# Contiguous DMA layouts for the streamed weights and for the spilled x1 rows, with the x1 reload split per chunk

A Trainium2 kernel in raw Bass, reviewed for correctness before it was run.

## The reference

~~~python
import numpy as np
import jax
import jax.numpy as jnp
def _softmax(x, axis=-1):
    return jax.nn.softmax(x, axis=axis)
def _gelu(x):
    return jax.nn.gelu(x, approximate=True)
def _silu(x):
    return jax.nn.silu(x)
def _sigmoid(x):
    return jax.nn.sigmoid(x)
def _layernorm(x, axis=-1, eps=1e-05):
    m = jnp.mean(x, axis=axis, keepdims=True)
    v = jnp.var(x, axis=axis, keepdims=True)
    return (x - m) / jnp.sqrt(v + eps)
def _scatter_add(tgt, idx, src, axis=0):
    return tgt.at[idx].add(src)
def _segment_sum(src, seg, n):
    return jax.ops.segment_sum(src, seg, n)
kernel_name = 'mk_seq_postln_d1_jaxref_r8_73ab13'
def setup_inputs(seed: int=0):
    np.random.seed(seed)
    _w = jnp.asarray
    def _L0_attn_setup():
        import jax, jax.numpy as jnp
        import numpy as np
        HIDDEN = 256
        KEY = 256
        EPS = 1e-05
        key = jax.random.key(seed)
        k1, k2, k3 = jax.random.split(key, 3)
        B, S = (4, 256)
        x = jax.random.normal(k1, (B, S, HIDDEN), dtype=jnp.float32)
        bq = 1.0 / np.sqrt(HIDDEN)
        qkv = jax.random.uniform(k2, (HIDDEN, KEY * 3), minval=-bq, maxval=bq, dtype=jnp.float32)
        bo = 1.0 / np.sqrt(KEY)
        o_proj = jax.random.uniform(k3, (KEY, HIDDEN), minval=-bo, maxval=bo, dtype=jnp.float32)
        gamma = jnp.ones((HIDDEN,), dtype=jnp.float32)
        beta = jnp.zeros((HIDDEN,), dtype=jnp.float32)
        return {'x': x, 'qkv': qkv, 'o_proj': o_proj, 'gamma': gamma, 'beta': beta}
    _L0_attn_in = _L0_attn_setup()
    def _L0_ffn_setup():
        import jax, jax.numpy as jnp
        import numpy as np
        import math
        B, S, D = (2, 256, 256)
        H, HD = (16, 128)
        E, I = (4, 256)
        TOP_K = 2
        ROPE_THETA = 10000.0
        def _layernorm(x, w, b):
            mu = jnp.mean(x, axis=-1, keepdims=True)
            var = jnp.mean(jnp.square(x - mu), axis=-1, keepdims=True)
            return (x - mu) * jax.lax.rsqrt(var + 1e-05) * w + b
        def _rotate_half(x):
            x1, x2 = jnp.split(x, 2, axis=-1)
            return jnp.concatenate((-x2, x1), axis=-1)
        def _attention(h, wq, bq, wk, bk, wv, bv, wo, bo):
            b, s, _ = h.shape
            q = (h @ wq + bq).reshape(b, s, H, HD).transpose(0, 2, 1, 3)
            k = (h @ wk + bk).reshape(b, s, H, HD).transpose(0, 2, 1, 3)
            v = (h @ wv + bv).reshape(b, s, H, HD).transpose(0, 2, 1, 3)
            inv_freq = 1.0 / ROPE_THETA ** (jnp.arange(0, HD, 2, dtype=jnp.float32) / HD)
            freqs = jnp.arange(s, dtype=jnp.float32)[:, None] * inv_freq[None, :]
            emb = jnp.concatenate((freqs, freqs), axis=-1)
            cos = jnp.cos(emb)[None, None]
            sin = jnp.sin(emb)[None, None]
            q = q * cos + _rotate_half(q) * sin
            k = k * cos + _rotate_half(k) * sin
            scores = jnp.einsum('bhqd,bhkd->bhqk', q, k) / math.sqrt(HD)
            causal = jnp.tril(jnp.ones((s, s), bool))
            scores = jnp.where(causal[None, None], scores, jnp.finfo(jnp.float32).min)
            probs = jax.nn.softmax(scores.astype(jnp.float32), axis=-1).astype(q.dtype)
            out = jnp.einsum('bhqk,bhkd->bhqd', probs, v)
            out = out.transpose(0, 2, 1, 3).reshape(b, s, H * HD)
            return out @ wo + bo
        def _moe(h, w_gate, we1, be1, we2, be2):
            b, s, d = h.shape
            x = h.reshape(-1, d)
            t = x.shape[0]
            raw = jax.nn.softmax(x @ w_gate, axis=-1)
            top_vals, top_idx = jax.lax.top_k(raw, TOP_K)
            w = jax.nn.softmax(top_vals, axis=-1)
            comb = jnp.zeros((t, E), x.dtype).at[jnp.arange(t)[:, None], top_idx].add(w)
            hmid = jax.nn.gelu(jnp.einsum('td,edi->tei', x, we1) + be1[None], approximate=False)
            eout = jnp.einsum('tei,eid->ted', hmid, we2) + be2[None]
            out = jnp.einsum('te,ted->td', comb, eout)
            return out.reshape(b, s, d)
        key = jax.random.key(seed)
        ks = jax.random.split(key, 20)
        s = 0.02
        p = {'hidden_states': jax.random.normal(ks[0], (B, S, D), jnp.float32), 'wq': jax.random.normal(ks[1], (D, H * HD), jnp.float32) * s, 'bq': jnp.zeros((H * HD,), jnp.float32), 'wk': jax.random.normal(ks[2], (D, H * HD), jnp.float32) * s, 'bk': jnp.zeros((H * HD,), jnp.float32), 'wv': jax.random.normal(ks[3], (D, H * HD), jnp.float32) * s, 'bv': jnp.zeros((H * HD,), jnp.float32), 'wo': jax.random.normal(ks[4], (H * HD, D), jnp.float32) * s, 'bo': jnp.zeros((D,), jnp.float32), 'ln1_w': jnp.ones((D,), jnp.float32), 'ln1_b': jnp.zeros((D,), jnp.float32), 'ln2_w': jnp.ones((D,), jnp.float32), 'ln2_b': jnp.zeros((D,), jnp.float32), 'w_gate': jax.random.normal(ks[5], (D, E), jnp.float32) * s, 'we1': jax.random.normal(ks[6], (E, D, I), jnp.float32) * s, 'be1': jnp.zeros((E, I), jnp.float32), 'we2': jax.random.normal(ks[7], (E, I, D), jnp.float32) * s, 'be2': jnp.zeros((E, D), jnp.float32)}
        return p
    _L0_ffn_in = _L0_ffn_setup()
    _d = {'L0_attn_x': _L0_attn_in['x'], 'L0_attn_qkv': _L0_attn_in['qkv'], 'L0_attn_o_proj': _L0_attn_in['o_proj'], 'L0_attn_gamma': _L0_attn_in['gamma'], 'L0_attn_beta': _L0_attn_in['beta'], 'L0_ffn_wq': _L0_ffn_in['wq'], 'L0_ffn_bq': _L0_ffn_in['bq'], 'L0_ffn_wk': _L0_ffn_in['wk'], 'L0_ffn_bk': _L0_ffn_in['bk'], 'L0_ffn_wv': _L0_ffn_in['wv'], 'L0_ffn_bv': _L0_ffn_in['bv'], 'L0_ffn_wo': _L0_ffn_in['wo'], 'L0_ffn_bo': _L0_ffn_in['bo'], 'L0_ffn_ln1_w': _L0_ffn_in['ln1_w'], 'L0_ffn_ln1_b': _L0_ffn_in['ln1_b'], 'L0_ffn_ln2_w': _L0_ffn_in['ln2_w'], 'L0_ffn_ln2_b': _L0_ffn_in['ln2_b'], 'L0_ffn_w_gate': _L0_ffn_in['w_gate'], 'L0_ffn_we1': _L0_ffn_in['we1'], 'L0_ffn_be1': _L0_ffn_in['be1'], 'L0_ffn_we2': _L0_ffn_in['we2'], 'L0_ffn_be2': _L0_ffn_in['be2']}
    _x0 = _d['L0_attn_x']
    _d['L0_attn_x'] = jax.random.normal(jax.random.fold_in(jax.random.key(seed), 1), (2, 1024, 256), dtype=_x0.dtype)
    del _x0
    return _d
def reference(L0_attn_x, L0_attn_qkv, L0_attn_o_proj, L0_attn_gamma, L0_attn_beta, L0_ffn_wq, L0_ffn_bq, L0_ffn_wk, L0_ffn_bk, L0_ffn_wv, L0_ffn_bv, L0_ffn_wo, L0_ffn_bo, L0_ffn_ln1_w, L0_ffn_ln1_b, L0_ffn_ln2_w, L0_ffn_ln2_b, L0_ffn_w_gate, L0_ffn_we1, L0_ffn_be1, L0_ffn_we2, L0_ffn_be2):
    def _L0_attn_ref(x, qkv, o_proj, gamma, beta):
        import jax, jax.numpy as jnp
        import numpy as np
        HIDDEN = 256
        KEY = 256
        EPS = 1e-05
        residual = x
        mu = jnp.mean(x, axis=-1, keepdims=True)
        var = jnp.mean((x - mu) ** 2, axis=-1, keepdims=True)
        x_norm = (x - mu) / jnp.sqrt(var + EPS) * gamma + beta
        q = x_norm @ qkv[:, :KEY]
        k = x_norm @ qkv[:, KEY:2 * KEY]
        v = x_norm @ qkv[:, 2 * KEY:]
        scale = 1.0 / jnp.sqrt(jnp.float32(KEY))
        scores = jnp.einsum('bsk,btk->bst', q, k) * scale
        S_len = x.shape[1]
        causal = jnp.tril(jnp.ones((S_len, S_len), dtype=bool))
        scores = jnp.where(causal[None], scores, -jnp.inf)
        attn = jax.nn.softmax(scores, axis=-1)
        out = attn @ v
        out = out @ o_proj
        return out + residual
    def _L0_ffn_ref(hidden_states, wq, bq, wk, bk, wv, bv, wo, bo, ln1_w, ln1_b, ln2_w, ln2_b, w_gate, we1, be1, we2, be2):
        import jax, jax.numpy as jnp
        import numpy as np
        import math
        B, S, D = (2, 256, 256)
        H, HD = (16, 128)
        E, I = (4, 256)
        TOP_K = 2
        ROPE_THETA = 10000.0
        def _layernorm(x, w, b):
            mu = jnp.mean(x, axis=-1, keepdims=True)
            var = jnp.mean(jnp.square(x - mu), axis=-1, keepdims=True)
            return (x - mu) * jax.lax.rsqrt(var + 1e-05) * w + b
        def _rotate_half(x):
            x1, x2 = jnp.split(x, 2, axis=-1)
            return jnp.concatenate((-x2, x1), axis=-1)
        def _attention(h, wq, bq, wk, bk, wv, bv, wo, bo):
            b, s, _ = h.shape
            q = (h @ wq + bq).reshape(b, s, H, HD).transpose(0, 2, 1, 3)
            k = (h @ wk + bk).reshape(b, s, H, HD).transpose(0, 2, 1, 3)
            v = (h @ wv + bv).reshape(b, s, H, HD).transpose(0, 2, 1, 3)
            inv_freq = 1.0 / ROPE_THETA ** (jnp.arange(0, HD, 2, dtype=jnp.float32) / HD)
            freqs = jnp.arange(s, dtype=jnp.float32)[:, None] * inv_freq[None, :]
            emb = jnp.concatenate((freqs, freqs), axis=-1)
            cos = jnp.cos(emb)[None, None]
            sin = jnp.sin(emb)[None, None]
            q = q * cos + _rotate_half(q) * sin
            k = k * cos + _rotate_half(k) * sin
            scores = jnp.einsum('bhqd,bhkd->bhqk', q, k) / math.sqrt(HD)
            causal = jnp.tril(jnp.ones((s, s), bool))
            scores = jnp.where(causal[None, None], scores, jnp.finfo(jnp.float32).min)
            probs = jax.nn.softmax(scores.astype(jnp.float32), axis=-1).astype(q.dtype)
            out = jnp.einsum('bhqk,bhkd->bhqd', probs, v)
            out = out.transpose(0, 2, 1, 3).reshape(b, s, H * HD)
            return out @ wo + bo
        def _moe(h, w_gate, we1, be1, we2, be2):
            b, s, d = h.shape
            x = h.reshape(-1, d)
            t = x.shape[0]
            raw = jax.nn.softmax(x @ w_gate, axis=-1)
            top_vals, top_idx = jax.lax.top_k(raw, TOP_K)
            w = jax.nn.softmax(top_vals, axis=-1)
            comb = jnp.zeros((t, E), x.dtype).at[jnp.arange(t)[:, None], top_idx].add(w)
            hmid = jax.nn.gelu(jnp.einsum('td,edi->tei', x, we1) + be1[None], approximate=False)
            eout = jnp.einsum('tei,eid->ted', hmid, we2) + be2[None]
            out = jnp.einsum('te,ted->td', comb, eout)
            return out.reshape(b, s, d)
        a = _attention(_layernorm(hidden_states, ln1_w, ln1_b), wq, bq, wk, bk, wv, bv, wo, bo)
        h = hidden_states + a
        m = _moe(_layernorm(h, ln2_w, ln2_b), w_gate, we1, be1, we2, be2)
        return h + m
    x = L0_attn_x
    x = _layernorm(x + _L0_attn_ref(x, L0_attn_qkv, L0_attn_o_proj, L0_attn_gamma, L0_attn_beta), axis=-1)
    x = _layernorm(x + _L0_ffn_ref(x, L0_ffn_wq, L0_ffn_bq, L0_ffn_wk, L0_ffn_bk, L0_ffn_wv, L0_ffn_bv, L0_ffn_wo, L0_ffn_bo, L0_ffn_ln1_w, L0_ffn_ln1_b, L0_ffn_ln2_w, L0_ffn_ln2_b, L0_ffn_w_gate, L0_ffn_we1, L0_ffn_be1, L0_ffn_we2, L0_ffn_be2), axis=-1)
    return x
_drawn_inputs = setup_inputs
def setup_inputs(seed=0):
    import zlib
    import numpy as np
    out = dict(_drawn_inputs(seed))
    spreads = {'L0_attn_gamma': (1.0, 0.6),
     'L0_attn_beta': (0.0, 0.542),
     'L0_ffn_bq': (0.0, 0.8),
     'L0_ffn_bk': (0.0, 0.8),
     'L0_ffn_bv': (0.0, 0.1),
     'L0_ffn_bo': (0.0, 0.1),
     'L0_ffn_ln1_w': (1.0, 0.6),
     'L0_ffn_ln1_b': (0.0, 0.531),
     'L0_ffn_ln2_w': (1.0, 0.6),
     'L0_ffn_ln2_b': (0.0, 0.8),
     'L0_ffn_be1': (0.0, 0.8),
     'L0_ffn_be2': (0.0, 0.284)}
    factors = {'L0_ffn_wq': 8.0, 'L0_ffn_wk': 8.0, 'L0_ffn_wv': 2.768, 'L0_ffn_we1': 2.771}
    for name, (base, spread) in spreads.items():
        noise = np.random.default_rng([zlib.crc32(name.encode()), seed]).standard_normal(out[name].shape)
        drawn = base * np.exp(spread * noise) if base else spread * noise
        out[name] = jnp.asarray(drawn.astype(out[name].dtype))
    for name, factor in factors.items():
        out[name] = (out[name] * factor).astype(out[name].dtype)
    return out
~~~

## The kernel before

This version passed the check below.

Parts that the change does not touch are left out, as marked.

~~~python
from contextlib import ExitStack
import numpy as np
import concourse.bass as bass
from concourse import mybir
F32 = mybir.dt.float32
F32R = mybir.dt.float32r
BF16 = mybir.dt.bfloat16
ALU = mybir.AluOpType
ACT = mybir.ActivationFunctionType
AX = mybir.AxisListType
P = 128
BATCH, T, D = 2, 1024, 256
NT = T // P
KD = D // P
HEADS, HD = 16, 128
PAIRS = HEADS // 2
EXPERTS, INNER = 4, 256
EPS = 1e-5
CH = 512
NC = T // CH
TC = CH // P
MASKED = -1e30
ABOVE_ALL = 3e38
S1_SCALE = 1.0 / 16.0
ROOT_SCALE = float(HD ** -0.25)
THETA = 10000.0
UNITS = 2 + BATCH * HEADS
LAST = UNITS - 1
HEAD_UNITS = range(2, UNITS)
# ... lines 30 to 43 left out
VALUES = values_of(LAST) + 1
QK_JC = ((0, 0), (1, 0), (0, 1), (1, 1))
TG = [[i + 1] if i < 4 else [4, i - 3] for i in range(NT)]
LN_VECTORS = (0, 0, 1, 1, 2, 2)
LN_JOBS = 6
END_JOB = 6
LAST_EXPERT = (BATCH - 1, NC * EXPERTS - 1)
SCALED = (3, 2)
TAIL = ((0, 1), (2,), (3,))
VEC_ROWS = 68
class Event:
    def __init__(self, sem, order, step=1):
        self.sem, self.step, self.signalled = sem, step, 0
        self.place = {key: n for n, key in enumerate(order)}
    def at(self, *key):
        return (self.place[key] + 1) * self.step
    def up(self, *key):
        assert self.place[key] == self.signalled, key
        self.signalled += 1
        return self.step
class Steps:
    def __init__(self, sem):
        self.sem, self.n = sem, 0
    def next(self):
        self.n += 1
        return self.n
def build(nc, A):
    with ExitStack() as ctx:
        def sb(name, shape, dt=F32):
            return ctx.enter_context(nc.sbuf_tensor(name, shape, dt))
        def sem(name):
            return ctx.enter_context(nc.semaphore(name))
        def event(name, order, step=1):
            return Event(sem(name), list(order), step)
        spill = nc.dram_tensor("x1_rows", (BATCH, T, D), F32).ap()
        ps_s = ctx.enter_context(nc.psum_tensor("ps_s", [P, 4, CH], F32))
        ps_t = ctx.enter_context(nc.psum_tensor("ps_t", [P, 2, CH], F32))
        ps_m = ctx.enter_context(nc.psum_tensor("ps_m", [P, 2, CH], F32))
        ident = sb("ident", [P, P])
        causal = sb("causal", [P, T], BF16)
        minus_half = sb("minus_half", [P, 2 * TC])
        zero = sb("zero", [P, 1])
        held = sb("held", [P, 1])
        rope = sb("rope", [P, 2, T])
        cos_t, sin_t = rope[:, 0, :], rope[:, 1, :]
        x1_back = rope[:, :, :].rearrange("p a (t d) -> p (a t) d", d=D)
        vec = sb("vec", [P, VEC_ROWS])
        ln_w = vec[:, 0:6].rearrange("p (m k) -> p m k", k=KD)
        ln_b = vec[:, 6:12].rearrange("p (m k) -> p m k", k=KD)
        be1 = vec[:, 12:20].rearrange("p (e i) -> p e i", i=2)
        bv = vec[:, 20:36]
        w_gate = sb("w_gate", [P, KD, EXPERTS])
        bqk = sb("bqk", [P, 2, HEADS])
        bo = sb("bo", [P, D])
        bv_sum = sb("bv_sum", [P, D])
# ... lines 99 to 101 left out
        bob = sb("bob", [P, 1, D])
        hT_hi = sb("hT_hi", [P, BATCH, KD, T], F32R)
        hT_lo = sb("hT_lo", [P, BATCH, KD, T], F32R)
        acc = sb("acc", [P, BATCH, NT, D])
        qk_hi = sb("qk_hi", [P, 2, 2, T], F32R)
        qk_lo = sb("qk_lo", [P, 2, 2, T], F32R)
        v_hi = sb("v_hi", [P, 2, NT, D], F32R)
        v_lo = sb("v_lo", [P, 2, NT, D], F32R)
        pT_hi = sb("pT_hi", [P, NT, CH], F32R)
        pT_lo = sb("pT_lo", [P, NT, CH], F32R)
        oT_hi = sb("oT_hi", [P, CH], F32R)
        oT_lo = sb("oT_lo", [P, CH], F32R)
        prob_s = sb("prob_s", [P, 10 * P])
        prob_b = sb("prob_b", [P, 2, T])
        nothing = prob_b[:, 0, 0:P]
        out_st = prob_b[:, :, :].rearrange("p a (t d) -> p (a t) d", d=D)
        work = sb("work", [P, 7, CH])
        qb, qs, qc = work[:, 0:2, :], work[:, 2:4, :], work[:, 4:7, :]
        gelu = work[:, 0:2, :]
        be2 = work[:, 4:6, :].rearrange("p a (e n) -> p (a e) n", n=D)
        attn_st = work[:, 0:4, :]
        wst = sb("wst", [P, 2, CH])
        wqk_st = wst[:, 0, :].rearrange("p (j k n) -> p j k n", j=2, k=KD)
        wv_st = wst[:, 1, :].rearrange("p (k n) -> p k n", k=KD)
        wo_st = sb("wo_st", [P, D])
        wqk_hi = sb("wqk_hi", [P, 2, 2, KD, HD], F32R)
        wqk_lo = sb("wqk_lo", [P, 2, 2, KD, HD], F32R)
        wv_hi = sb("wv_hi", [P, KD, D], F32R)
        wv_lo = sb("wv_lo", [P, KD, D], F32R)
        wo_hi = sb("wo_hi", [P, 2, D], F32R)
        wo_lo = sb("wo_lo", [P, 2, D], F32R)
        rows = sb("rows", [P, TC, D])
        hf = sb("hf", [P, KD, CH])
        stats = sb("stats", [P, NC, TC, 6])
        mv = sb("mv", [P, NC, TC, 2])
        var = sb("var", [P, NC, 2, TC])
        recip = sb("recip", [P, NC, TC])
        rstd = sb("rstd", [P, NC, 2, TC])
        nmr = sb("nmr", [P, NC, TC])
        nmax = sb("nmax", [P, 2, NT])
        rsum = sb("rsum", [P, 2, NT])
        rinv = sb("rinv", [P, 2, NT])
        logit = sb("logit", [P, NT, EXPERTS])
        prob4 = sb("prob4", [P, NT, EXPERTS])
        beats = sb("beats", [P, NT, EXPERTS, EXPERTS])
        rank = sb("rank", [P, NT, EXPERTS])
        is1 = sb("is1", [P, NT, EXPERTS])
        is2 = sb("is2", [P, NT, EXPERTS])
        g1 = sb("g1", [P, NT, 1])
        g2 = sb("g2", [P, NT, 1])
        g3 = sb("g3", [P, NT, 1])
        g4 = sb("g4", [P, NT, 1])
        e21 = sb("e21", [P, NT, 1])
        comb = sb("comb", [P, BATCH, NT, EXPERTS])
        heads4 = [(u, x) for u in HEAD_UNITS for x in range(4)]
        all4 = [(u, x) for u in range(UNITS) for x in range(4)]
        tiles8 = [(u, i) for u in range(UNITS) for i in range(NT)]
        t_groups = [(u, i, j) for u in range(UNITS) for i in range(NT) for j in range(len(TG[i]))]
        outs2 = [(u, c) for u in HEAD_UNITS for c in range(NC)]
        outs4 = [(u, c, g) for u in HEAD_UNITS for c in range(NC) for g in range(2)]
        first4 = [(u, c, g) for u in range(2) for c in range(NC) for g in range(2)]
        v_groups = [(s, g) for s in range(VALUES) for g in range(4)]
        jobs = [(job, c) for job in range(END_JOB + BATCH) for c in range(NC)][:-1]
        ln_tiles = [(job, c, k) for job in range(LN_JOBS) for c in range(NC) for k in range(KD)]
        later = [key for key in ln_tiles if key[0] >= 1]
        pair_halves = [(p, h) for p in range(PAIRS) for h in range(2)]
        chunks = [(b, c) for b in range(BATCH) for c in range(NC)]
        mids = [(b, n) for b in range(BATCH) for n in range(16)]
        we_pieces = [(m, e) for m in (2, 1) for e in range(EXPERTS)]
        const_done = sem("const_done")
        nothing_done = sem("nothing_done")
        x_ld = {(b, c, g): sem(f"x_ld_{b}{c}{g}") for b, c in chunks for g in range(2)}
        bo_ld = sem("bo_ld")
        w_attn_ld = [sem(f"w_attn_ld_{m}") for m in range(2)]
# ... lines 176 to 189 left out
        ln_links = Steps(sem("ln_links"))
        ln_var = event("ln_var", jobs)
        ln_rstd = event("ln_rstd", jobs)
        ln_nmr = event("ln_nmr", [key for key in jobs if key[0] >= 5])
        ln_x1 = event("ln_x1", [(*key, t) for key in jobs if key[0] in (2, 3) for t in range(TC)])
        rows_dve = event("rows_dve", [(*key, t) for key in jobs if key[0] in (0, 1, 4) for t in range(TC)])
        rows_act = event("rows_act", [(*key, t) for key in jobs if key[0] in (2, 3, 5) for t in range(TC)])
        tail_var = [sem(f"tail_var_{g}") for g in range(len(TAIL))]
        tail_rstd = [sem(f"tail_rstd_{g}") for g in range(len(TAIL))]
        tail_rows_done = [sem(f"tail_rows_done_{g}") for g in range(len(TAIL))]
        rows_end = event("rows_end", [(*key, t) for key in jobs if key[0] >= END_JOB for t in range(TC)])
        ln_mm = event("ln_mm", ln_tiles)
        ln_f = event("ln_f", ln_tiles)
        hT_lo_dve = event("hT_lo_dve", ln_tiles[:4])
        hT_hi_act = event("hT_hi_act", later)
        hT_lo_pool = event("hT_lo_pool", later)
        doubled = event("doubled", chunks)
        spilled = {key: sem(f"spilled_{key[0]}{key[1]}") for key in chunks}
        x1_ld = event("x1_ld", [(b,) for b in range(BATCH)], 16)
        x1_added = event("x1_added", chunks)
        bob_mm = sem("bob_mm")
        bv_links = Steps(sem("bv_links"))
        bv_added = event("bv_added", pair_halves)
        bv_hi_done = sem("bv_hi_done")
        bv_lo_done = sem("bv_lo_done")
        bob_done = sem("bob_done")
        bob_added = event("bob_added", chunks)
        wqk_ld = event("wqk_ld", pair_halves, 32)
        wqk_hi_done = event("wqk_hi_done", pair_halves)
        wqk_lo_done = event("wqk_lo_done", pair_halves)
        wv_ld = event("wv_ld", [(p,) for p in range(PAIRS)], 16)
        wv_hi_done = event("wv_hi_done", [(p,) for p in range(PAIRS)])
        wv_lo_done = event("wv_lo_done", [(p,) for p in range(PAIRS)])
        wo_ld = event("wo_ld", pair_halves, 16)
        wo_hi_done = event("wo_hi_done", pair_halves)
        wo_lo_done = event("wo_lo_done", pair_halves)
        qk_mm = event("qk_mm", all4)
        first_hi = event("first_hi", all4[:8])
        first_lo = event("first_lo", all4[:8])
        qb_done = event("qb_done", heads4)
        swapped = [event(f"swapped_{s}", [(u, x) for u, x in heads4 if x % 2 == s], 32) for s in range(2)]
        sin_done = event("sin_done", heads4)
        cos_done = event("cos_done", heads4)
        rope_done = event("rope_done", heads4)
        qk_hi_done = event("qk_hi_done", heads4)
        qk_lo_done = event("qk_lo_done", heads4)
# ... lines 236 to 247 left out
        o_lo = event("o_lo", outs2)
        rinv_done = event("rinv_done", [(u, c) for u in range(UNITS) for c in range(NC)])
        wo_mm = event("wo_mm", outs4)
        acc_done = event("acc_done", first4 + outs4)
        we_ld = [event(f"we_ld_{s}", [(m, e) for m, e in we_pieces if e % 2 == s], 16) for s in range(2)]
        we_hi = event("we_hi", we_pieces)
        we_lo = event("we_lo", we_pieces)
        gate_mm = event("gate_mm", chunks)
        gate_got = event("gate_got", chunks)
        gate_links = Steps(sem("gate_links"))
        gate_in = event("gate_in", [(b, n) for b in range(BATCH) for n in range(2)])
        gate_exp = event("gate_exp", [(b, n) for b in range(BATCH) for n in range(2)])
        gated = event("gated", [(b,) for b in range(BATCH)])
        mid_mm = event("mid_mm", mids)
        gelu_done = event("gelu_done", mids)
# ... lines 263 to 273 left out
        tail_stored = sem("tail_stored")
        stored = [event(f"stored_{c}", [(b,) for b in range(BATCH)], 32) for c in range(NC)]
        def flat(x):
            return x.rearrange("p a n -> p (a n)")
        def rows_event(job):
# ... lines 279 to 302 left out
        def t_bank(u, i, j):
            return ps_t[:, t_mm.place[u, i, j] % 2, :]
        def tiles_of(c):
            return slice(TC * c, TC * (c + 1))
        scaled = prob_s[:, 0:T]
# ... lines 308 to 312 left out
        def we1_part(n, e, k):
            return flat((qk_hi, qk_lo)[n][:, 0])[:, (2 * e + k) * INNER:(2 * e + k + 1) * INNER]
        def we2_part(n, e, k):
            return (v_hi, v_lo)[n][:, 0, 2 * e + k, :]
# ... lines 317 to 335 left out
        def _(pe):
# ... lines 337 to 359 left out
            def product(out, lhs, rhs, first, last):
                for k, (x, y) in enumerate(((0, 0), (0, 1), (1, 0))):
                    ins = pe.matmul(out, lhs[x], rhs[y], start=first and k == 0, stop=last and k == 2)
                return ins
# ... lines 364 to 487 left out
            def transposes(u, i):
                pe.wait_ge(exp_done.sem, exp_done.at(u, i))
                for j, size in enumerate(TG[i]):
                    m = t_mm.place[u, i, j]
                    if m >= 2:
# ... lines 493 to 511 left out
            def outputs(u, c):
# ... lines 513 to 517 left out
                for j in range(tiles):
# ... lines 519 to 521 left out
                    slot = j + (4 if c == 0 else 0)
                    vals = slice(h * HD, (h + 1) * HD)
                    last = product(out[:, off:CH], (v_hi[:, s, j, vals], v_lo[:, s, j, vals]),
                                   (pT_hi[:, slot, off:CH], pT_lo[:, slot, off:CH]), j == 0, j == tiles - 1)
# ... lines 526 to 543 left out
            def gate_logits(b, c):
# ... lines 545 to 548 left out
                for t in range(TC):
                    for k in range(KD):
                        last = pe.matmul(out[:, t * EXPERTS:(t + 1) * EXPERTS], hf[:, k, t * P:(t + 1) * P],
                                         w_gate[:, k, :], start=(k == 0), stop=(k == KD - 1))
                last.then_inc(gate_mm.sem, gate_mm.up(b, c))
            def expert_in(b, u):
                c, e = u // EXPERTS, u % EXPERTS
                if e == 0:
                    await_hT(4 + b, c)
# ... lines 558 to 566 left out
            def expert_out(b, u):
                e = u % EXPERTS
                if b == 0 and u < EXPERTS:
                    pe.wait_ge(we_lo.sem, we_lo.at(2, e))
                if (b, u) != LAST_EXPERT:
# ... lines 572 to 859 left out
        def _(act):
# ... lines 861 to 866 left out
            def high_bias_row():
                act.wait_ge(bv_added.sem, bv_added.at(PAIRS - 1, 1))
                act.activation(bv_hi[:, :], bv_sum[:, :], ACT.Copy).then_inc(bv_hi_done, 1)
            def high_fold(m):
# ... lines 871 to 977 left out
            def high_qk_weights(p, h):
                act.wait_ge(wqk_ld.sem, wqk_ld.at(p, h))
                if p:
                    act.wait_ge(qk_mm.sem, qk_mm.at(unit_of(p - 1, 1, h), 3))
                act.activation(wqk_hi[:, h].rearrange("p j k n -> p (j k n)"), wst[:, 0, :], ACT.Copy,
                               scale=ROOT_SCALE).then_inc(wqk_hi_done.sem, wqk_hi_done.up(p, h))
            def high_v_weights(p):
                act.wait_ge(wv_ld.sem, wv_ld.at(p))
                act.wait_ge(v_mm.sem, v_mm.at(2 * p + 1, 3))
                act.activation(flat(wv_hi[:, :, :]), wst[:, 1, :],
# ... lines 988 to 1017 left out
            def high_expert(m, e):
                act.wait_ge(we_ld[e % 2].sem, we_ld[e % 2].at(m, e))
                if e == 0:
                    if m == 2:
                        act.wait_ge(pv_mm.sem, pv_mm.at(LAST - 2, 1))
                    else:
                        act.wait_ge(s_mm.sem, s_mm.at(LAST - 1, NT - 1))
                act.activation(we_dst(m, e, 0), wst[:, e % 2, :], ACT.Copy).then_inc(we_hi.sem, we_hi.up(m, e))
            def gelu_mid(b, n):
                act.wait_ge(mid_mm.sem, mid_mm.at(b, n))
# ... lines 1028 to 1031 left out
                act.activation(gelu[:, n % 2, :], m_bank("mid", b, n), ACT.Gelu,
                               bias=be1[:, n // 2 % EXPERTS, n % 2:n % 2 + 1]).then_inc(gelu_done.sem, gelu_done.up(b, n))
            def high_mid(b, n):
                u = n // 2
# ... lines 1036 to 1372 left out
        def _(dve):
# ... lines 1374 to 1376 left out
            def low_fold(m):
                dve.wait_ge(fold_hi[m], 1)
                hi, lo = (wo_hi, wo_lo) if m == 3 else (wv_hi, wv_lo)
                dve.scalar_tensor_tensor(flat(lo[:, :, :]), m_bank("fold", m), S1_SCALE if m == 3 else 1.0,
                                         flat(hi[:, :, :]).bitcast(F32), ALU.mult, ALU.subtract).then_inc(fold_lo[m], 1)
            def half_stats(g):
                dve.wait_ge(x_ld[0, 0, g], 16)
# ... lines 1384 to 1559 left out
            def invert(u, c):
                dve.wait_ge(exp_done.sem, exp_done.at(u, TC * c + TC - 1))
                dve.reciprocal(rinv[:, u % 2, tiles_of(c)], rsum[:, u % 2, tiles_of(c)]).then_inc(
                    rinv_done.sem, rinv_done.up(u, c))
            def accumulate(u, c, g):
# ... lines 1565 to 1571 left out
                else:
                    before = same_rows_before(u)
                    if before is None:
                        dve.wait_ge(ln_x1.sem, ln_x1.at(2 + b, c, 2 * g + 1))
                        dve.wait_ge(spilled[b, c], 16)
                    else:
                        dve.wait_ge(acc_done.sem, acc_done.at(before, c, g))
                    dve.wait_ge(wo_mm.sem, wo_mm.at(u, c, g))
                    src = m_bank("wo", u, c, g)
                for t in range(2):
                    tile = TC * c + 2 * g + t
                    last = dve.scalar_tensor_tensor(acc[:, b, tile, :], src[:, t * D:(t + 1) * D],
                                                    rinv[:, u % 2, tile:tile + 1], acc[:, b, tile, :], ALU.mult, ALU.add)
                last.then_inc(acc_done.sem, acc_done.up(u, c, g))
            def gate_copy(b, c):
                dve.wait_ge(gate_mm.sem, gate_mm.at(b, c))
                dve.tensor_copy(logit[:, tiles_of(c), :], m_bank("gate", b, c)[:, 0:TC * EXPERTS].rearrange(
                    "p (t e) -> p t e", e=EXPERTS)).then_inc(gate_got.sem, gate_got.up(b, c))
            def gating_1(b):
                wide = [P, NT, EXPERTS]
                dve.wait_ge(gate_got.sem, gate_got.at(b, 1))
                link(dve.tensor_reduce(g1[:, :, :], logit[:, :, :], AX.X, ALU.max), gate_links)
                dve.tensor_tensor(logit[:, :, :], logit[:, :, :], g1[:, :, :].to_broadcast(wide),
                                  ALU.subtract).then_inc(gate_in.sem, gate_in.up(b, 0))
            def gating_2(b):
                wide = [P, NT, EXPERTS]
                dve.wait_ge(gate_exp.sem, gate_exp.at(b, 0))
                link(dve.tensor_reduce(g2[:, :, :], prob4[:, :, :], AX.X, ALU.add), gate_links)
                link(dve.reciprocal(g3[:, :, :], g2[:, :, :]), gate_links)
                link(dve.tensor_tensor(prob4[:, :, :], prob4[:, :, :], g3[:, :, :].to_broadcast(wide), ALU.mult), gate_links)
                for a in range(EXPERTS):
                    if a:
                        last = dve.tensor_tensor(beats[:, :, 0:a, a], prob4[:, :, a:a + 1].to_broadcast([P, NT, a]),
                                                 prob4[:, :, 0:a], ALU.is_gt)
                    if a + 1 < EXPERTS:
                        last = dve.tensor_tensor(beats[:, :, a + 1:, a],
                                                 prob4[:, :, a:a + 1].to_broadcast([P, NT, EXPERTS - 1 - a]),
                                                 prob4[:, :, a + 1:], ALU.is_ge)
                link(last, gate_links)
# ... lines 1611 to 1618 left out
            def gating_3(b):
                wide = [P, NT, EXPERTS]
                dve.wait_ge(gate_exp.sem, gate_exp.at(b, 1))
                link(dve.tensor_scalar(g2[:, :, :], e21[:, :, :], 1.0, None, ALU.add), gate_links)
# ... lines 1623 to 1627 left out
            def mix_tile(t):
                b, (c, e) = LAST_EXPERT[0], (NC - 1, EXPERTS - 1)
                if t == 2:
                    dve.wait_ge(tile_mm, 1)
# ... lines 1632 to 1636 left out
                tile = TC * c + t
                ins = dve.scalar_tensor_tensor(acc[:, b, tile, :], out,
                                               comb[:, b, tile, e:e + 1], acc[:, b, tile, :], ALU.mult, ALU.add)
                if t == 2:
                    ins.then_inc(tile_mixed, 1)
                else:
                    ins.then_inc(mixed.sem, mixed.up(b, 15))
            def mix(b, u, g):
                c, e, n = u // EXPERTS, u % EXPERTS, 2 * u + g
                bank = ps_s[:, n % 4, :]
                dve.wait_ge(out_mm.sem, out_mm.at(b, n))
                if (b, c) != (BATCH - 1, NC - 1) or e not in SCALED:
                    if n == 0 and b == 0:
                        dve.wait_ge(be2_ld, 16)
                    halves = bank.rearrange("p (t d) -> p t d", d=D)
                    link(dve.tensor_tensor(halves, halves, be2[:, e:e + 1, :].to_broadcast([P, 2, D]), ALU.add), mix_links)
                if e == 0:
                    dve.wait_ge(gated.sem, gated.at(b))
                    dve.wait_ge(x1_added.sem, x1_added.at(b, c))
                    if c and b:
                        dve.wait_ge(bias_added.sem, bias_added.at(SCALED[-1]))
                else:
                    dve.wait_ge(mixed.sem, mixed.at(b, n - 2))
                for t in range(2):
                    tile = TC * c + 2 * g + t
                    last = dve.scalar_tensor_tensor(acc[:, b, tile, :], bank[:, t * D:(t + 1) * D],
                                                    comb[:, b, tile, e:e + 1], acc[:, b, tile, :], ALU.mult, ALU.add)
                last.then_inc(mixed.sem, mixed.up(b, n))
            def start():
# ... lines 1666 to 1985 left out
        def _(pool):
# ... lines 1987 to 2001 left out
            def ln_power(job, c):
# ... lines 2003 to 2008 left out
                n = 2 if job in (2, 3) else 1
                pool.tensor_tensor(flat(rstd[:, c, 0:n, :]), flat(var[:, c, 0:n, :]), minus_half[:, 0:n * TC],
                                   ALU.pow).then_inc(ln_rstd.sem, ln_rstd.up(job, c))
            def half_power(g):
# ... lines 2013 to 2034 left out
            def low_v_weights(p):
                pool.wait_ge(wv_hi_done.sem, wv_hi_done.at(p))
                pool.tensor_tensor(flat(wv_lo[:, :, :]), wst[:, 1, :], flat(wv_hi[:, :, :]).bitcast(F32),
                                   ALU.subtract).then_inc(wv_lo_done.sem, wv_lo_done.up(p))
            def low_o_weights(p, h):
# ... lines 2040 to 2055 left out
                cols = slice(c * CH, (c + 1) * CH)
                pool.wait_ge(qk_hi_done.sem, qk_hi_done.at(u, x))
                pool.tensor_tensor(qk_lo[:, u % 2, j, cols], qc[:, ring3(u, x), :], qk_hi[:, u % 2, j, cols].bitcast(F32),
                                   ALU.subtract).then_inc(qk_lo_done.sem, qk_lo_done.up(u, x))
            def low_expert(m, e):
                pool.wait_ge(we_hi.sem, we_hi.at(m, e))
                pool.tensor_tensor(we_dst(m, e, 1), wst[:, e % 2, :], we_dst(m, e, 0).bitcast(F32),
                                   ALU.subtract).then_inc(we_lo.sem, we_lo.up(m, e))
            def add_row(b, c):
                if b == 0 and c == 0:
                    pool.wait_ge(bob_done, 1)
                pool.wait_ge(acc_done.sem, acc_done.at(unit_of(PAIRS - 1, b, 1), c, 1))
                x = acc[:, b, tiles_of(c), :]
                pool.tensor_tensor(x, x, bob[:, :, :].to_broadcast([P, TC, D]),
                                   ALU.add).then_inc(bob_added.sem, bob_added.up(b, c))
            def add_x1(b, c):
                ready = rows_event(4 + b)
                pool.wait_ge(ready.sem, ready.at(4 + b, c, TC - 1))
                pool.wait_ge(x1_ld.sem, x1_ld.at(b))
                if (b, c) == (0, 0):
                    pool.wait_ge(gate_in.sem, gate_in.at(0, 1))
                x = flat(acc[:, b, tiles_of(c), :])
                pool.tensor_tensor(x, x, flat(x1_back[:, tiles_of(c), :]),
                                   ALU.add).then_inc(x1_added.sem, x1_added.up(b, c))
            def add_scaled(e):
                b, c = LAST_EXPERT[0], NC - 1
                pool.wait_ge(bias_scaled.sem, bias_scaled.at(e))
                if e == SCALED[0]:
                    pool.wait_ge(x1_added.sem, x1_added.at(b, c))
                else:
                    pool.wait_ge(bias_added.sem, bias_added.at(SCALED[0]))
                x = flat(acc[:, b, tiles_of(c), :])
                pool.tensor_tensor(x, x, scaled, ALU.add).then_inc(bias_added.sem, bias_added.up(e))
            def low_mid(b, n):
                pool.wait_ge(mid_hi_done.sem, mid_hi_done.at(b, n))
                u = n // 2
                pool.tensor_tensor(mid_part(1, u, n % 2), gelu[:, n % 2, :], mid_part(0, u, n % 2).bitcast(F32),
# ... lines 2093 to 2241 left out
            ends()
        @block.sync
        def _(sp):
            def load_x(b, c):
                for g in range(2):
                    part = slice(TC * c + 2 * g, TC * c + 2 * g + 2)
                    sp.dma_start(acc[:, b, part, :], A["x_tiles"][b, c, :, 2 * g:2 * g + 2, :]).then_inc(x_ld[b, c, g], 16)
            def load_half(g):
                part = slice(2 * g, 2 * g + 2)
                sp.dma_start(acc[:, 0, part, :], A["x_tiles"][0, 0, :, part, :]).then_inc(x_ld[0, 0, g], 16)
            def load_first():
                sp.dma_start(attn_st[:, 0:2, :], A["attn_w"][:, 0:2, :]).then_inc(w_attn_ld[0], 16)
            def load_rest():
                sp.dma_start(attn_st[:, 2:4, :], A["attn_w"][:, 2:4, :]).then_inc(w_attn_ld[1], 16)
            def load_rope():
                for dst, src in ((cos_t, A["rope_cos"]), (sin_t, A["rope_sin"])):
                    sp.dma_start(dst, src).then_inc(rope_ld, 16)
            def load_qk_weights(p, h):
                cols = slice((2 * p + h) * HD, (2 * p + h + 1) * HD)
                if (p, h) != (0, 0):
                    sp.wait_ge(wqk_lo_done.sem, wqk_lo_done.place[p, h])
                for j, name in enumerate(("wq", "wk")):
                    sp.dma_start(wqk_st[:, j], A["L0_ffn_" + name][:, cols].rearrange("(k p) n -> p k n", p=P)).then_inc(wqk_ld.sem, 16)
                wqk_ld.up(p, h)
            def load_v_weights(p):
                cols = slice(2 * p * HD, 2 * (p + 1) * HD)
                if p:
                    sp.wait_ge(wv_lo_done.sem, p)
                sp.dma_start(wv_st, A["L0_ffn_wv"][:, cols].rearrange("(k p) n -> p k n", p=P)).then_inc(wv_ld.sem, wv_ld.up(p))
            def load_o_weights(p, h):
                n = wo_ld.place[p, h]
                if n:
                    sp.wait_ge(wo_lo_done.sem, n)
                    sp.wait_ge(bv_added.sem, n)
                sp.dma_start(wo_st[:, :], A["L0_ffn_wo"][(2 * p + h) * HD:(2 * p + h + 1) * HD, :]).then_inc(wo_ld.sem, wo_ld.up(p, h))
            def swap(u, x):
                sp.wait_ge(qb_done.sem, qb_done.at(u, x))
                before = q_before(u, x, 2)
                if before:
                    sp.wait_ge(rope_done.sem, rope_done.at(*before))
                half = HD // 2
                sp.dma_start(qs[0:half, x % 2, :], qb[half:HD, x % 2, :]).then_inc(swap_of(u, x).sem, 16)
                sp.dma_start(qs[half:HD, x % 2, :], qb[0:half, x % 2, :]).then_inc(swap_of(u, x).sem, 16)
                swap_of(u, x).up(u, x)
            def dram_rows(x, b, c):
                return x[b].rearrange("(t p) d -> p t d", p=P)[:, tiles_of(c), :]
            def keep_x1(b, c):
                sp.wait_ge(ln_x1.sem, ln_x1.at(2 + b, c, TC - 1))
                sp.dma_start(dram_rows(spill, b, c), acc[:, b, tiles_of(c), :]).then_inc(spilled[b, c], 16)
            def load_x1(b):
                for c in range(NC):
                    sp.wait_ge(spilled[b, c], 16)
                if b == 0:
                    sp.wait_ge(rope_done.sem, rope_done.at(LAST, 3))
                else:
                    sp.wait_ge(x1_added.sem, x1_added.at(0, 1))
                sp.dma_start(x1_back, spill[b].rearrange("(t p) d -> p t d", p=P)).then_inc(x1_ld.sem, x1_ld.up(b))
            def load_expert(m, e):
                n = we_hi.place[m, e]
                if n >= 2:
                    sp.wait_ge(we_lo.sem, n - 1)
                else:
                    sp.wait_ge(wqk_lo_done.sem, wqk_lo_done.at(PAIRS - 1, 1))
                    sp.wait_ge(wv_lo_done.sem, wv_lo_done.at(PAIRS - 1))
                src = A["L0_ffn_we1" if m == 1 else "L0_ffn_we2"][e].rearrange("(k p) n -> p k n", p=P)
                sp.dma_start(wst[:, e % 2, :].rearrange("p (k n) -> p k n", k=KD), src).then_inc(we_ld[e % 2].sem, we_ld[e % 2].up(m, e))
            def load_be2():
                sp.wait_ge(qk_lo_done.sem, qk_lo_done.at(LAST, 3))
                sp.dma_start(flat(be2), A["L0_ffn_be2"].rearrange("e n -> (e n)").partition_broadcast(P)).then_inc(be2_ld, 16)
            def store(b, c):
                for g in range(2):
                    sp.wait_ge(rows_end.sem, rows_end.at(END_JOB + b, c, 2 * g + 1))
                    sp.dma_start(dram_rows(A["out"], b, c)[:, 2 * g:2 * g + 2, :],
                                 out_st[:, TC * c + 2 * g:TC * c + 2 * g + 2, :]).then_inc(stored[c].sem, 16)
                stored[c].up(b)
            def store_tail(g):
                b, c = LAST_EXPERT[0], NC - 1
                first, end = TAIL[g][0], TAIL[g][-1] + 1
                sp.wait_ge(tail_rows_done[g], 1)
                sp.dma_start(dram_rows(A["out"], b, c)[:, first:end, :],
                             out_st[:, TC * c + first:TC * c + end, :]).then_inc(tail_stored, 16)
            def finish():
                sp.wait_ge(stored[0].sem, stored[0].at(1))
                sp.wait_ge(stored[1].sem, stored[1].at(0))
                sp.wait_ge(tail_stored, 16 * len(TAIL))
            def load_vectors():
                sp.dma_start(bo[:, :], A["L0_ffn_bo"].partition_broadcast(P)).then_inc(bo_ld, 16)
                for k in range(KD):
                    sp.dma_start(w_gate[:, k, :], A["L0_ffn_w_gate"][k * P:(k + 1) * P, :]).then_inc(moe_ld, 16)
            def start():
                load_half(0)
# ... lines 2333 to 2359 left out
            def head(u):
                n, p, r = u + 1, pair_of(u), (u - 2) % 4
                swap(n, 0)
                if r == 0 and p + 1 < PAIRS:
                    load_qk_weights(p + 1, 0)
                    load_v_weights(p + 1)
# ... lines 2366 to 2371 left out
                if r == 3:
                    load_o_weights(p + 1, 1)
            def ends():
                swap(LAST - 1, 0)
                load_expert(2, 0)
                swap(LAST - 1, 1)
                load_expert(2, 1)
                swap(LAST - 1, 2)
                swap(LAST - 1, 3)
                swap(LAST, 0)
                load_expert(2, 3)
                load_expert(2, 2)
                swap(LAST, 1)
                swap(LAST, 2)
                swap(LAST, 3)
                load_expert(1, 0)
                load_expert(1, 1)
                load_expert(1, 2)
                load_x1(0)
                load_x1(1)
                load_expert(1, 3)
                load_be2()
                store(0, 0)
                store(0, 1)
                store(1, 0)
                store_tail(1)
                store_tail(0)
                store_tail(2)
                finish()
            start()
            for u in range(3, LAST - 2):
                head(u)
            ends()
_INS = ["L0_ffn_wq", "L0_ffn_wk", "L0_ffn_wv", "L0_ffn_wo", "L0_ffn_bo", "L0_ffn_w_gate", "L0_ffn_we1", "L0_ffn_we2",
        "L0_ffn_be2"]
_COLUMNS = ["L0_attn_gamma", "L0_ffn_ln1_w", "L0_ffn_ln2_w", "L0_attn_beta", "L0_ffn_ln1_b", "L0_ffn_ln2_b",
            "L0_ffn_be1", "L0_ffn_bv", "L0_ffn_bq", "L0_ffn_bk"]
def _by_partition(rows):
    return np.asarray(rows).reshape(-1, P, rows.shape[-1]).transpose(1, 0, 2)
def _laid_out(inputs):
    q, k, v = (np.asarray(inputs["L0_attn_qkv"])[:, m * D:(m + 1) * D].T for m in range(3))
    tiles = [_by_partition(w) for w in (q, k, v, inputs["L0_attn_o_proj"])]
    return {
        "x_tiles": np.asarray(inputs["L0_attn_x"]).reshape(BATCH, NC, TC, P, D).transpose(0, 1, 3, 2, 4),
        "attn_w": np.stack(tiles, axis=1).reshape(P, 4, KD * D),
        "vectors": np.concatenate([np.asarray(inputs[n]).reshape(-1, P) for n in _COLUMNS]).T,
    }
def _rope_tables():
    inv = (np.float32(1.0) / np.float32(THETA) ** (np.arange(0, HD, 2, dtype=np.float32) / np.float32(HD))).astype(np.float32)
    angle = np.concatenate([inv, inv])[:, None] * np.arange(T, dtype=np.float32)[None, :]
    sign = np.where(np.arange(HD) < HD // 2, -1.0, 1.0).astype(np.float32)[:, None]
    return np.cos(angle).astype(np.float32), (np.sin(angle) * sign).astype(np.float32)
def kernel(**inputs):
    import concourse.bacc as bacc
    from concourse.bass_utils import run_bass_kernel_spmd
    nc = bacc.Bacc("TRN2", target_bir_lowering=False, num_devices=1, dynamic_dma_scratch_size=1024)
    arrays, dram = {}, {}
    cos, sin = _rope_tables()
    for name, a in [(n, inputs[n]) for n in _INS] + [*_laid_out(inputs).items(), ("rope_cos", cos), ("rope_sin", sin)]:
        a = np.ascontiguousarray(a)
        arrays[f"in_{name}"] = a
        dram[name] = nc.dram_tensor(f"in_{name}", a.shape, mybir.dt.from_np(a.dtype), kind="ExternalInput").ap()
    dram["out"] = nc.dram_tensor("out_rows", (BATCH, T, D), F32, kind="ExternalOutput").ap()
# ... lines 2435 to 2438 left out
~~~

## The change

Of the weights streamed during the kernel, wq, wk, wv, we1 and we2 are rearranged on the host into `head_qk`, `pair_v`, `expert_1` and `expert_2`, so each of their loads is one DMA with one long contiguous run per partition. The DRAM spill of x1 takes the same partition-major form, `(BATCH, NC, P, TC * D)`. The reload of x1 is split from one DMA per batch into one per chunk, so `add_x1(b, c)` waits only for its own half and the next batch's half can load as soon as its slot is free.

~~~diff
--- before.py
+++ after.py
@@ -74,9 +74,9 @@
         def sem(name):
             return ctx.enter_context(nc.semaphore(name))
         def event(name, order, step=1):
             return Event(sem(name), list(order), step)
-        spill = nc.dram_tensor("x1_rows", (BATCH, T, D), F32).ap()
+        spill = nc.dram_tensor("x1_rows", (BATCH, NC, P, TC * D), F32).ap()
         ps_s = ctx.enter_context(nc.psum_tensor("ps_s", [P, 4, CH], F32))
         ps_t = ctx.enter_context(nc.psum_tensor("ps_t", [P, 2, CH], F32))
         ps_m = ctx.enter_context(nc.psum_tensor("ps_m", [P, 2, CH], F32))
         ident = sb("ident", [P, P])
@@ -121,9 +121,8 @@
         be2 = work[:, 4:6, :].rearrange("p a (e n) -> p (a e) n", n=D)
         attn_st = work[:, 0:4, :]
         wst = sb("wst", [P, 2, CH])
         wqk_st = wst[:, 0, :].rearrange("p (j k n) -> p j k n", j=2, k=KD)
-        wv_st = wst[:, 1, :].rearrange("p (k n) -> p k n", k=KD)
         wo_st = sb("wo_st", [P, D])
         wqk_hi = sb("wqk_hi", [P, 2, 2, KD, HD], F32R)
         wqk_lo = sb("wqk_lo", [P, 2, 2, KD, HD], F32R)
         wv_hi = sb("wv_hi", [P, KD, D], F32R)
@@ -204,18 +203,18 @@
         hT_hi_act = event("hT_hi_act", later)
         hT_lo_pool = event("hT_lo_pool", later)
         doubled = event("doubled", chunks)
         spilled = {key: sem(f"spilled_{key[0]}{key[1]}") for key in chunks}
-        x1_ld = event("x1_ld", [(b,) for b in range(BATCH)], 16)
+        x1_ld = event("x1_ld", chunks, 16)
         x1_added = event("x1_added", chunks)
         bob_mm = sem("bob_mm")
         bv_links = Steps(sem("bv_links"))
         bv_added = event("bv_added", pair_halves)
         bv_hi_done = sem("bv_hi_done")
         bv_lo_done = sem("bv_lo_done")
         bob_done = sem("bob_done")
         bob_added = event("bob_added", chunks)
-        wqk_ld = event("wqk_ld", pair_halves, 32)
+        wqk_ld = event("wqk_ld", pair_halves, 16)
         wqk_hi_done = event("wqk_hi_done", pair_halves)
         wqk_lo_done = event("wqk_lo_done", pair_halves)
         wv_ld = event("wv_ld", [(p,) for p in range(PAIRS)], 16)
         wv_hi_done = event("wv_hi_done", [(p,) for p in range(PAIRS)])
@@ -2070,9 +2069,9 @@
                                    ALU.add).then_inc(bob_added.sem, bob_added.up(b, c))
             def add_x1(b, c):
                 ready = rows_event(4 + b)
                 pool.wait_ge(ready.sem, ready.at(4 + b, c, TC - 1))
-                pool.wait_ge(x1_ld.sem, x1_ld.at(b))
+                pool.wait_ge(x1_ld.sem, x1_ld.at(b, c))
                 if (b, c) == (0, 0):
                     pool.wait_ge(gate_in.sem, gate_in.at(0, 1))
                 x = flat(acc[:, b, tiles_of(c), :])
                 pool.tensor_tensor(x, x, flat(x1_back[:, tiles_of(c), :]),
@@ -2256,19 +2255,15 @@
             def load_rope():
                 for dst, src in ((cos_t, A["rope_cos"]), (sin_t, A["rope_sin"])):
                     sp.dma_start(dst, src).then_inc(rope_ld, 16)
             def load_qk_weights(p, h):
-                cols = slice((2 * p + h) * HD, (2 * p + h + 1) * HD)
                 if (p, h) != (0, 0):
                     sp.wait_ge(wqk_lo_done.sem, wqk_lo_done.place[p, h])
-                for j, name in enumerate(("wq", "wk")):
-                    sp.dma_start(wqk_st[:, j], A["L0_ffn_" + name][:, cols].rearrange("(k p) n -> p k n", p=P)).then_inc(wqk_ld.sem, 16)
-                wqk_ld.up(p, h)
+                sp.dma_start(wst[:, 0, :], A["head_qk"][2 * p + h]).then_inc(wqk_ld.sem, wqk_ld.up(p, h))
             def load_v_weights(p):
-                cols = slice(2 * p * HD, 2 * (p + 1) * HD)
                 if p:
                     sp.wait_ge(wv_lo_done.sem, p)
-                sp.dma_start(wv_st, A["L0_ffn_wv"][:, cols].rearrange("(k p) n -> p k n", p=P)).then_inc(wv_ld.sem, wv_ld.up(p))
+                sp.dma_start(wst[:, 1, :], A["pair_v"][p]).then_inc(wv_ld.sem, wv_ld.up(p))
             def load_o_weights(p, h):
                 n = wo_ld.place[p, h]
                 if n:
                     sp.wait_ge(wo_lo_done.sem, n)
@@ -2286,26 +2281,25 @@
             def dram_rows(x, b, c):
                 return x[b].rearrange("(t p) d -> p t d", p=P)[:, tiles_of(c), :]
             def keep_x1(b, c):
                 sp.wait_ge(ln_x1.sem, ln_x1.at(2 + b, c, TC - 1))
-                sp.dma_start(dram_rows(spill, b, c), acc[:, b, tiles_of(c), :]).then_inc(spilled[b, c], 16)
-            def load_x1(b):
-                for c in range(NC):
-                    sp.wait_ge(spilled[b, c], 16)
+                sp.dma_start(spill[b, c], flat(acc[:, b, tiles_of(c), :])).then_inc(spilled[b, c], 16)
+            def load_x1(b, c):
+                sp.wait_ge(spilled[b, c], 16)
                 if b == 0:
                     sp.wait_ge(rope_done.sem, rope_done.at(LAST, 3))
                 else:
-                    sp.wait_ge(x1_added.sem, x1_added.at(0, 1))
-                sp.dma_start(x1_back, spill[b].rearrange("(t p) d -> p t d", p=P)).then_inc(x1_ld.sem, x1_ld.up(b))
+                    sp.wait_ge(x1_added.sem, x1_added.at(0, c))
+                sp.dma_start(flat(x1_back[:, tiles_of(c), :]), spill[b, c]).then_inc(x1_ld.sem, x1_ld.up(b, c))
             def load_expert(m, e):
                 n = we_hi.place[m, e]
                 if n >= 2:
                     sp.wait_ge(we_lo.sem, n - 1)
                 else:
                     sp.wait_ge(wqk_lo_done.sem, wqk_lo_done.at(PAIRS - 1, 1))
                     sp.wait_ge(wv_lo_done.sem, wv_lo_done.at(PAIRS - 1))
-                src = A["L0_ffn_we1" if m == 1 else "L0_ffn_we2"][e].rearrange("(k p) n -> p k n", p=P)
-                sp.dma_start(wst[:, e % 2, :].rearrange("p (k n) -> p k n", k=KD), src).then_inc(we_ld[e % 2].sem, we_ld[e % 2].up(m, e))
+                sp.dma_start(wst[:, e % 2, :], A["expert_1" if m == 1 else "expert_2"][e]).then_inc(
+                    we_ld[e % 2].sem, we_ld[e % 2].up(m, e))
             def load_be2():
                 sp.wait_ge(qk_lo_done.sem, qk_lo_done.at(LAST, 3))
                 sp.dma_start(flat(be2), A["L0_ffn_be2"].rearrange("e n -> (e n)").partition_broadcast(P)).then_inc(be2_ld, 16)
             def store(b, c):
@@ -2386,10 +2380,12 @@
                 swap(LAST, 3)
                 load_expert(1, 0)
                 load_expert(1, 1)
                 load_expert(1, 2)
-                load_x1(0)
-                load_x1(1)
+                load_x1(0, 0)
+                load_x1(0, 1)
+                load_x1(1, 0)
+                load_x1(1, 1)
                 load_expert(1, 3)
                 load_be2()
                 store(0, 0)
                 store(0, 1)
@@ -2401,18 +2397,24 @@
             start()
             for u in range(3, LAST - 2):
                 head(u)
             ends()
-_INS = ["L0_ffn_wq", "L0_ffn_wk", "L0_ffn_wv", "L0_ffn_wo", "L0_ffn_bo", "L0_ffn_w_gate", "L0_ffn_we1", "L0_ffn_we2",
-        "L0_ffn_be2"]
+_INS = ["L0_ffn_wo", "L0_ffn_bo", "L0_ffn_w_gate", "L0_ffn_be2"]
 _COLUMNS = ["L0_attn_gamma", "L0_ffn_ln1_w", "L0_ffn_ln2_w", "L0_attn_beta", "L0_ffn_ln1_b", "L0_ffn_ln2_b",
             "L0_ffn_be1", "L0_ffn_bv", "L0_ffn_bq", "L0_ffn_bk"]
 def _by_partition(rows):
     return np.asarray(rows).reshape(-1, P, rows.shape[-1]).transpose(1, 0, 2)
 def _laid_out(inputs):
     q, k, v = (np.asarray(inputs["L0_attn_qkv"])[:, m * D:(m + 1) * D].T for m in range(3))
     tiles = [_by_partition(w) for w in (q, k, v, inputs["L0_attn_o_proj"])]
+    wq, wk = (np.asarray(inputs[n]).reshape(KD, P, HEADS, HD) for n in ("L0_ffn_wq", "L0_ffn_wk"))
+    wv = np.asarray(inputs["L0_ffn_wv"]).reshape(KD, P, PAIRS, 2 * HD)
+    experts = [np.asarray(inputs[n]).reshape(EXPERTS, KD, P, D) for n in ("L0_ffn_we1", "L0_ffn_we2")]
     return {
+        "head_qk": np.stack([wq, wk]).transpose(3, 2, 0, 1, 4).reshape(HEADS, P, 2 * KD * HD),
+        "pair_v": wv.transpose(2, 1, 0, 3).reshape(PAIRS, P, KD * 2 * HD),
+        "expert_1": experts[0].transpose(0, 2, 1, 3).reshape(EXPERTS, P, KD * D),
+        "expert_2": experts[1].transpose(0, 2, 1, 3).reshape(EXPERTS, P, KD * D),
         "x_tiles": np.asarray(inputs["L0_attn_x"]).reshape(BATCH, NC, TC, P, D).transpose(0, 1, 3, 2, 4),
         "attn_w": np.stack(tiles, axis=1).reshape(P, 4, KD * D),
         "vectors": np.concatenate([np.asarray(inputs[n]).reshape(-1, P) for n in _COLUMNS]).T,
     }
~~~

## The check

The check is the build for the chip, then a run in the instruction-level simulator with its race detector on. The run must end, and the outputs must be finite and agree with the reference within bounds. The ways it can end:

A. it passes
B. a data race: two accesses to the same memory (SBUF, PSUM or DRAM) that nothing orders, a PSUM bank conflict among them
C. a semaphore race: a wait that different increments can meet, or an increment or clear that is not ordered with a wait and can change what the wait sees
D. deadlock or hang: instructions wait on each other for ever, whether the build finds the cycle, the simulator stops, or the run times out
E. NaN or inf turns up in an output or on the way
F. wrong values: finite, but they differ from the reference by more than the check allows
G. a read of memory that was never written or still holds another tile's data, or an access out of bounds
H. the build refuses the kernel: no space, an operand or instruction that the hardware rules do not allow, or a check of the builder such as low-precision accumulation
I. the chip stops the program with an error

## The review, before the run

**Host layouts.** `head_qk` stacks to [2, KD, P, HEADS, HD], and `transpose(3, 2, 0, 1, 4)` gives [HEADS, P, j, k, n]. That is the `(j k n)` order of `wqk_st`, 512 floats per partition.
- `pair_v` becomes [PAIRS, P, KD, 256], the order of the removed `wv_st`.
- `expert_1` and `expert_2` become [E, P, KD, 256], as the old `(k p) n -> p k n` gave.
- Among the shown users of slot 1, `high_v_weights` and `low_v_weights` read `wst[:, 1, :]`, so dropping `wv_st` is safe there. Values and dtypes are unchanged.

**Weight semaphores.** `wqk_ld` now has one DMA and step 16, and consumers use `.at(p, h)`. The next load waits `wqk_lo_done.place[p, h]`, so only one load is in flight. `wv_ld` keeps its guard. `we_ld` is still split by `e % 2`, and each reuse waits on `we_lo`. Safe.

**Spill.** `keep_x1` writes `spill[b, c]` as [P, 1024] from `flat(acc[:, b, tiles_of(c), :])`, and the reload uses the same order. Each reload waits for `spilled[b, c]`, which has one semaphore per chunk. RAW through DRAM is ordered.

**Reuse of `x1_back`.** Chunk 0 covers the cos table and chunk 1 the sin table. Both batch-0 loads wait `rope_done.at(LAST, 3)`. A batch-1 load into half c waits `x1_added.at(0, c)`, after Pool has read that half. WAR is ordered.

**Deadlock.** SP still reaches `load_expert(1, 3)` only after `x1_added(0, 1)`, as before. No new cycle appears. The `up` order matches `chunks`.

**`x1_ld`, the place that deserves the least trust.** It was one DMA per batch, and `load_x1(1)` waited `x1_added.at(0, 1)`. Pool reaches that only after its wait on the first load, so the two DMAs never overlapped.

Now `x1_ld = event("x1_ld", chunks, 16)` puts four DMAs on one semaphore, with targets 16, 32, 48 and 64. SP issues `load_x1(0, 0)` and `load_x1(0, 1)` back to back. The second waits only for `spilled[0, 1]` and for the `rope_done` value the first has already passed. Neither wait concerns the first DMA's completion, so both are in flight together.

Pool's `add_x1(0, 0)` waits `x1_ld >= 16`. The Trainium skill, "DMA: Bandwidth & Descriptors", says a DMA's 16 counts come from engines that finish independently, that one issuing queue does not complete in FIFO order, and that two in-flight DMAs on one semaphore can satisfy the earlier wait early. For example, 10 counts from (0, 0) plus 6 from (0, 1) make 16 while part of chunk 0 has not landed. Pool would then add stale cos values.

The same holds later:
- `load_x1(1, 0)` needs only `x1_added(0, 0)`, so its counts can help meet the 32 meant for (0, 1).
- `load_x1(1, 1)` needs only `x1_added(0, 1)`, so it can help meet the 48 meant for (1, 0).

The only waits that would separate adjacent DMAs are Pool waits that are themselves ambiguous.

The rest of the kernel avoids this pattern: `x_ld` per half, `spilled` per chunk, `swapped` and `we_ld` by parity. Where several DMAs share a count, as in `store`, the shown waits ask for the full total. `x1_ld` is now the one visible exception.

Benign timing may leave the values correct, since Pool probably reaches the wait long after both loads have landed. A race detector judges by ordering, so good timing does not close it. It could be reported as an unordered read of `x1_back`, but the direct fault is a wait that different increments can meet.

**Numerics and bounds.** Arithmetic is unchanged, and all new slices are [P, 512] or [P, 1024] on both sides.

Chances: A 13%, B 6%, C 76%, D 1%, E 0.5%, F 1%, G 1%, H 1%, I 0.5%.

Forecast: C.

## The result

The version failed with a semaphore race.

~~~text
SemaphoreRace: Pool (I-16707) waits for semaphore $156 x1_ld >= 16, which can be met by SP (I-17481) (incremented it to 16) and also by SP (I-17484) (incremented it to 32): on hardware the wait may pass after either.
~~~

## The repair

A later version passed the same check. Against the failing version:

~~~diff
--- before.py
+++ after.py
@@ -198,19 +198,19 @@
         tail_rows_done = [sem(f"tail_rows_done_{g}") for g in range(len(TAIL))]
         rows_end = event("rows_end", [(*key, t) for key in jobs if key[0] >= END_JOB for t in range(TC)])
         ln_mm = event("ln_mm", ln_tiles)
         ln_f = event("ln_f", ln_tiles)
         hT_lo_dve = event("hT_lo_dve", ln_tiles[:4])
         hT_hi_act = event("hT_hi_act", later)
         hT_lo_pool = event("hT_lo_pool", later)
         doubled = event("doubled", chunks)
         spilled = {key: sem(f"spilled_{key[0]}{key[1]}") for key in chunks}
-        x1_ld = event("x1_ld", chunks, 16)
+        x1_ld = {key: sem(f"x1_ld_{key[0]}{key[1]}") for key in chunks}
         x1_added = event("x1_added", chunks)
         bob_mm = sem("bob_mm")
         bv_links = Steps(sem("bv_links"))
         bv_added = event("bv_added", pair_halves)
         bv_hi_done = sem("bv_hi_done")
         bv_lo_done = sem("bv_lo_done")
         bob_done = sem("bob_done")
         bob_added = event("bob_added", chunks)
         wqk_ld = event("wqk_ld", pair_halves, 16)
@@ -2064,19 +2064,19 @@
                 if b == 0 and c == 0:
                     pool.wait_ge(bob_done, 1)
                 pool.wait_ge(acc_done.sem, acc_done.at(unit_of(PAIRS - 1, b, 1), c, 1))
                 x = acc[:, b, tiles_of(c), :]
                 pool.tensor_tensor(x, x, bob[:, :, :].to_broadcast([P, TC, D]),
                                    ALU.add).then_inc(bob_added.sem, bob_added.up(b, c))
             def add_x1(b, c):
                 ready = rows_event(4 + b)
                 pool.wait_ge(ready.sem, ready.at(4 + b, c, TC - 1))
-                pool.wait_ge(x1_ld.sem, x1_ld.at(b, c))
+                pool.wait_ge(x1_ld[b, c], 16)
                 if (b, c) == (0, 0):
                     pool.wait_ge(gate_in.sem, gate_in.at(0, 1))
                 x = flat(acc[:, b, tiles_of(c), :])
                 pool.tensor_tensor(x, x, flat(x1_back[:, tiles_of(c), :]),
                                    ALU.add).then_inc(x1_added.sem, x1_added.up(b, c))
             def add_scaled(e):
                 b, c = LAST_EXPERT[0], NC - 1
                 pool.wait_ge(bias_scaled.sem, bias_scaled.at(e))
                 if e == SCALED[0]:
@@ -2283,19 +2283,19 @@
             def keep_x1(b, c):
                 sp.wait_ge(ln_x1.sem, ln_x1.at(2 + b, c, TC - 1))
                 sp.dma_start(spill[b, c], flat(acc[:, b, tiles_of(c), :])).then_inc(spilled[b, c], 16)
             def load_x1(b, c):
                 sp.wait_ge(spilled[b, c], 16)
                 if b == 0:
                     sp.wait_ge(rope_done.sem, rope_done.at(LAST, 3))
                 else:
                     sp.wait_ge(x1_added.sem, x1_added.at(0, c))
-                sp.dma_start(flat(x1_back[:, tiles_of(c), :]), spill[b, c]).then_inc(x1_ld.sem, x1_ld.up(b, c))
+                sp.dma_start(flat(x1_back[:, tiles_of(c), :]), spill[b, c]).then_inc(x1_ld[b, c], 16)
             def load_expert(m, e):
                 n = we_hi.place[m, e]
                 if n >= 2:
                     sp.wait_ge(we_lo.sem, n - 1)
                 else:
                     sp.wait_ge(wqk_lo_done.sem, wqk_lo_done.at(PAIRS - 1, 1))
                     sp.wait_ge(wv_lo_done.sem, wv_lo_done.at(PAIRS - 1))
                 sp.dma_start(wst[:, e % 2, :], A["expert_1" if m == 1 else "expert_2"][e]).then_inc(
                     we_ld[e % 2].sem, we_ld[e % 2].up(m, e))
~~~

## Why

**The fault.** The change made `x1_ld` count four DMAs on one semaphore: `x1_ld = event("x1_ld", chunks, 16)`. Their order is `(0, 0)`, `(0, 1)`, `(1, 0)`, `(1, 1)`, so `at` gives 16, 32, 48 and 64. `ends()` in the sync block calls `load_x1` in that order, and each call issues one DMA that adds 16.

Nothing makes one of these DMAs wait for its neighbour to complete. For batch 0, `load_x1` waits only for `spilled[b, c]` and `rope_done.at(LAST, 3)`. The first call has already passed that `rope_done` value, and `spilled[0, 1]` concerns the spill, not the first reload. SP can therefore issue `(0, 1)` while `(0, 0)` is still in flight.

On the reading side, `add_x1(0, 0)` executes `pool.wait_ge(x1_ld.sem, x1_ld.at(b, c))` with value 16. Both DMAs feed the count, so 16 can be made up partly of the second DMA's increments.

The message fits this. The Pool wait is `x1_ld >= 16`, and only `(0, 0)` has that target. The SP instruction that brings the count to 16 is the first `load_x1`, and the one that brings it to 32 is the second. The assertion in `Event.up` fixes the order in which the code builds them, and the ids in the message, 17481 and 17484, run the same way.

**Why the earlier version passed.** It had one reload per batch. `load_x1(1)` waited for `x1_added.at(0, 1)`, which Pool signals only after its waits on the first reload. The two DMAs could not be in flight together, so 16 had one meaning.

**The later loads have the same shape by the code.** `(1, 0)` waits for `x1_added.at(0, 0)`, which follows Pool's wait meant for `(0, 0)` but no wait for `(0, 1)`. It can help meet the 32. `(1, 1)` waits for `x1_added.at(0, 1)`, which says nothing of `(1, 0)`, so it can help meet the 48. The printed message names only the first wait. Whether the checker would have reported the other two is not run.

**The repair.** `x1_ld = {key: sem(f"x1_ld_{key[0]}{key[1]}") for key in chunks}` gives each load its own semaphore. The DMA now ends in `.then_inc(x1_ld[b, c], 16)`, and Pool waits `pool.wait_ge(x1_ld[b, c], 16)`. Each semaphore receives 16 from one DMA, and the only shown wait on it is for 16, the full count. No other increment can meet that wait.

This cures the fault and does not merely quiet the checker: the add cannot start before the bytes it reads have landed. The three changed places belong together, and the repair has no unrelated line. The host layouts, the single `wqk_ld` DMA, the spill layout and the reload split all stay, and that version passed. They were not the fault.

A smaller variant would be two semaphores chosen by `c`, with waits of 16 and 32. `load_x1(1, c)` already waits for `x1_added.at(0, c)`, which follows Pool's wait on `(0, c)`. This is not run.

**Not settled.** Whether the failing version would have computed wrong values in the simulator is not shown.

## On a chip

It could do harm. The Trainium skill, "DMA: Bandwidth & Descriptors", reports that two DMAs in flight on one semaphore let a wait pass early on trn2, with partitions of the fresh chunk still stale; here, by the code, Pool could then add leftover rope-table values, or batch 0's x1 rows in the later case, to `acc`. Whether the timing of this kernel would ever bring that about is not shown.

## The review in hindsight

The forecast was right, and it named the wait and the pair of DMAs that the tool reported. The deciding step compared what each `load_x1` waits for before and after the split: "Neither wait concerns the first DMA's completion, so both are in flight together." The review then gave a concrete count, 10 plus 6, that meets 16 too early.

It also set good timing aside rather than letting it argue for a pass, and it chose the semaphore letter over the data-race letter for a stated reason.

One sentence is loose: "The only waits that would separate adjacent DMAs are Pool waits that are themselves ambiguous." By the code no wait separates adjacent loads at all. `load_x1(1, c)` waits for `x1_added.at(0, c)`, which concerns the load two places earlier. Read exactly, that is why two semaphores, one per `c`, might do; this is not run.

## What to carry to other kernels

When one DMA is split into several, look again at every semaphore it signals. For each wait on a shared running count, check whether any DMA beyond those the wait is meant for can be in flight before the wait passes; if one can, its increments may meet the wait early. Issue order on one queue does not rule this out, because a DMA runs on up to 16 engines that finish independently. Give DMAs that can be in flight together separate semaphores, unless the waits ask for the full total, as in `store`.
